# A change to a kernel

A Trainium2 kernel in raw Bass. Each change is traced through the code before it is run; then its result is given, and at the end why.

## The inputs

From the reference program:

~~~python
kernel_name = 'mk_adaln_d1_jaxref_r8_3c0ce7'
~~~

The reference program's inputs, by name, type and shape:

~~~text
L0_attn_hidden_states: float32 [1, 2048, 256]
L0_attn_in_proj_w: float32 [1024, 256]
L0_attn_conv_w: float32 [512, 1, 4]
L0_attn_conv_b: float32 [512]
L0_attn_x_proj_w: float32 [160, 512]
L0_attn_dt_proj_w: float32 [512, 128]
L0_attn_dt_proj_b: float32 [512]
L0_attn_A_log: float32 [512, 16]
L0_attn_D: float32 [512]
L0_attn_out_proj_w: float32 [256, 512]
L0_ffn_gate_w: float32 [64, 256]
L0_ffn_gu_w: float32 [64, 128, 256]
L0_ffn_dp_w: float32 [64, 256, 64]
L0_ffn_sh_gate_w: float32 [64, 256]
L0_ffn_sh_up_w: float32 [64, 256]
L0_ffn_sh_down_w: float32 [256, 64]
L0_ffn_sh_gate1_w: float32 [1, 256]
L0_c: float32 [1, 256]
L0_wmod: float32 [256, 1536]
~~~

## The kernel

This version passes the check below. Parts that the changes do not touch are left out, as marked.

~~~python
from contextlib import ExitStack
import concourse.bass as bass
from concourse import mybir
P = 128
def adaln_mamba_moe(nc, x_in, in_proj, conv_w, conv_b, x_proj, dt_proj, dt_b, a_log, d_skip,
                    out_proj, router, pair_w, cond, wmod, out):
    fp32 = mybir.dt.float32
    bf16 = mybir.dt.bfloat16
    i32 = mybir.dt.int32
    ALU = mybir.AluOpType
    ACT = mybir.ActivationFunctionType
    AX = mybir.AxisListType
    L, H = x_in.shape
    KH = H // P
    DB = conv_b.shape[1]
    TAPS = conv_w.shape[2]
    N = a_log.shape[2]
    R = dt_proj.shape[0]
    E = router.shape[2] - 1
    PAIRS = pair_w.shape[0]
    T = 512
    CH = L // T
    TT = T // P
    EPS = 1e-5
    BODIES = 8
    SLOTS = 4
    HALVES = 2
    LAST_BODIES = 3
# ... lines 29 to 33 left out
    QUARTERS = SLOTS * BODIES
# ... lines 35 to 37 left out
    PIECES = KH + DB + 2 + DB
    ROUND = PIECES + DB
    TINY = 2.0 ** -7
    FREE = 1
    ctx = ExitStack()
    with ctx:
        def sb(name, shape, dt=fp32):
            return ctx.enter_context(nc.sbuf_tensor(name, shape, dt))
        def sem(name):
            return ctx.enter_context(nc.semaphore(name))
        w_in = sb("w_in", [P, KH, 2 * DB * P])
        w_conv = sb("w_conv", [P, DB, TAPS])
        b_conv = sb("b_conv", [P, DB])
        w_xp = sb("w_xp", [P, DB, R + 2 * N])
        w_dt = sb("w_dt", [R, DB * P])
        b_dt = sb("b_dt", [P, DB])
        a_neg = sb("a_neg", [P, DB, N])
# ... lines 55 to 57 left out
        ident = sb("ident", [P, P])
# ... lines 59 to 63 left out
        root_bias = sb("root_bias", [P, 1])
        mod_col = sb("mod_col", [P, 6 * KH])
# ... lines 66 to 68 left out
        x_tok = [sb(f"x_tok{i}", [P, TT, H]) for i in range(2)]
        x_norm = sb("x_norm", [P, TT, H])
# ... lines 71 to 76 left out
        h_attn = sb("h_attn", [P, KH, T])
        h_moe = sb("h_moe", [P, KH, T])
        u_raw = sb("u_raw", [P, DB, TAPS - 1 + T])
# ... lines 80 to 84 left out
        dt_low = sb("dt_low", [R, T])
        bc_low = sb("bc_low", [2 * N, T])
        tmp_a = sb("tmp_a", [P, DB, T])
        tmp_b = sb("tmp_b", [P, DB, T])
        tmp_c = sb("tmp_c", [P, DB, T])
        small_e = x_norm[:, 0:2, :].rearrange("p t h -> p (t h)").bitcast(mybir.dt.uint8) \
# ... lines 91 to 113 left out
        w_tok = sb("w_tok", [P, TT, E + 2])
# ... lines 115 to 117 left out
        bank = [ctx.enter_context(nc.psum_tensor(f"bank{i}", [P, T], fp32)) for i in range(8)]
        gate_ps, up_ps, out_ps = bank[0:2], bank[2], bank[4:6]
        b_ps = bank[3]
# ... lines 121 to 123 left out
            return ((p - 1) * (BODIES - 1) - 1 + i) * HALVES + hf + 1
        def da_banks(p, i):
            return 2 if p == 0 or isinstance(i, int) and i == 0 else 1
        def da_bank(p, i, e):
            if da_banks(p, i) == 1 or e == 0:
# ... lines 129 to 137 stand in the diff
        def reads(done):
            c, rest = divmod(done, ROUND)
            return c * (PIECES - DB) + min(rest, KH) + max(min(rest, PIECES) - KH - DB, 0)
        def pieces_in_flight(index):
            return 1 if index < ROUND + PIECES or index % ROUND > PIECES else 0
        logits_ps, w_ps = bank[3], bank[5]
        out_t_ps = (bank[0], bank[2])
        cond_in = sem("cond_in")
        conv_in = sem("conv_in")
        weights_in = sem("weights_in")
        waits_passed = sem("waits_passed")
        ident_ready = sem("ident_ready")
        dve_setup = sem("dve_setup")
        dve_setup_steps = sem("dve_setup_steps")
# ... lines 152 to 156 left out
        a_ready = sem("a_ready")
        x_arrived = sem("x_arrived")
# ... lines 159 to 161 left out
        xn_ready = sem("xn_ready")
        xn2_ready = sem("xn2_ready")
        xn2T_ready = sem("xn2T_ready")
        piece_ready = sem("piece_ready")
        piece_read = sem("piece_read")
        z_ready = sem("z_ready")
        z_read = sem("z_read")
        hist_saved = sem("hist_saved")
        u_raw_ready = sem("u_raw_ready")
        tap_ready = sem("tap_ready")
        conv_ready = sem("conv_ready")
        u_th_ready = sem("u_th_ready")
        u_ready = sem("u_ready")
        y_started = sem("y_started")
        bc_written = sem("bc_written")
        abs_ready = sem("abs_ready")
# ... lines 178 to 183 stand in the diff
        c_arrived = [sem(f"c_arrived{i}") for i in range(HALVES)]
        b_ps_ready = sem("b_ps_ready")
        dbu_shared = sem("dbu_shared")
        dbu_done = [sem(f"dbu_done{i}") for i in range(HALVES)]
        da_ready = sem("da_ready")
# ... lines 189 to 222 left out
        SA, CA, GA, SB, CB, GB = range(6)
# ... lines 224 to 227 left out
        NLOAD = 16 * (KH + 7)
        def is_shared(j):
            return isinstance(j, int) and j == PAIRS - 1
        def rows_of(j):
            return slice(0, SH) if is_shared(j) else slice(0, P)
        def at_quarters(eng, p, quarter, piece):
            first = BODIES if p < CH - 1 else LAST_BODIES
            for k in range(first * SLOTS):
                quarter(k // SLOTS, k % SLOTS)
                piece(k)
            if first < BODIES:
                with eng.Fori(first, BODIES) as i:
                    for c in range(SLOTS):
                        quarter(i, c)
# ... lines 242 to 251 stand in the diff
                sp.dma_start(dst[:], src).then_inc(weights_in, 16)
            for k in range(KH):
                sp.dma_start(wmod_sb(k)[:, 2 * H:], wmod[:, k, 2 * H:]).then_inc(weights_in, 16)
            for dst, src in [(w_out, out_proj), (w_rt, router)]:
                sp.dma_start(dst[:], src).then_inc(weights_in, 16)
            def load_x(c):
                if c >= 2:
                    sp.wait_ge(x_free, (c - 1) * (TT // 2))
# ... lines 260 to 266 stand in the diff
                sp.dma_start(b_rep[:, hf, :], bc_dram[p % 2][bass.ds(i * HALVES + hf, 1), :].to_broadcast([P, T])) \
                    .then_inc(b_arrived[hf], 16)
            def load_c(p, i, hf):
                wait_alone(sp, prod_done[hf], (i + p * BODIES) * SLOTS + FREE)
                sp.dma_start(c_repl[:, hf, :],
                             bc_dram[p % 2][bass.ds(i * HALVES + hf + N, 1), :].to_broadcast([P, T])) \
                    .then_inc(c_arrived[hf], 16)
            def load_gate_up(m, j, s):
                if not isinstance(j, int) or j >= SLOTS:
                    sp.wait_ge(up_ready, j - SLOTS + m * PAIRS + 1)
                elif m > 0:
                    sp.wait_ge(up_ready, m * PAIRS - (SLOTS - j) % SLOTS)
                sp.dma_start(w_gu[:, s, :], pair_w[bass.ds(j, 1), :, 0:GU].rearrange("a p n -> (a p) n")) \
                    .then_inc(gu_arrived[s], 16)
            def load_down(m, j, s, before):
                wait_alone(sp, pair_done[s], m * LOADS[s] + before + FREE)
# ... lines 283 to 289 left out
            def store(m):
                sp.wait_ge(out_ready, (m + 1) * (TT // 2))
# ... lines 292 to 294 left out
            for p in range(CH + 1):
# ... lines 296 to 299 left out
                if scan:
                    sp.wait_ge(bc_written, 16 * (p + 1))
                def quarter(i, c):
                    if scan and c % 2 == 0:
                        load_b(p, i, c // 2)
                    if moe and isinstance(i, int) and i == 1 and c == 0:
                        sp.wait_ge(w_written, 16 * (m + 1))
# ... lines 307 to 340 left out
            sp.wait_ge(stored, 16 * CH + FREE)
            sp.wait_ge(w_written, 16 * CH)
            sp.wait_ge(bc_written, 16 * CH)
        @block.gpsimd
        def _(pool):
            for signal in prod_done + carry_saved:
                pool.sem_inc(signal, FREE)
            nc.gpsimd.memset(ident[:], 0.0).then_inc(ident_ready, 1)
# ... lines 349 to 351 left out
            def make_dtu(p):
# ... lines 353 to 355 left out
                for half in range(2):
                    blocks = slice(2 * half, 2 * half + 2)
# ... lines 358 to 360 left out
            def quarter(p, i, c):
# ... lines 362 to 366 left out
                for e in range(2):
                    d = 2 * r + e
                    pool.wait_ge(scan_done, g * 2 * SLOTS + 2 * c + e + 1 + 2 * FREE)
                    nc.gpsimd.tensor_tensor(prod[:, r, e, :], states[:, hf, d, :], c_repl[:, hf, :],
                                            ALU.mult).then_inc(prod_done[hf], 1)
# ... lines 372 to 374 left out
                    if p > 0:
                        pool.wait_ge(y_started, p)
                        pool.wait_ge(prod_done[hf], g * SLOTS + d + 1 + FREE)
                        nc.gpsimd.tensor_tensor(y[:, d, :], y[:, d, :], prod[:, r, e, :],
                                                ALU.add).then_inc(acc_done, 1)
# ... lines 380 to 401 left out
        def _(sca):
            sca.wait_ge(cond_in, 16 * (KH + 1))
            nc.scalar.activation(c_th[:], c_col[:], ACT.Tanh, scale=0.5).then_inc(silu_c_th, 1)
            sca.wait_ge(dve_setup, 1)
            def modulate(dst, ps, cj, sj, k, done):
                nc.scalar.activation(dst[:, k, :], ps[:], ACT.Identity, bias=col(sj, k), scale=col(cj, k)) \
                    .then_inc(done, 1)
            def gate_piece(p, k):
                if 1 <= k < 1 + DB:
                    b = k - 1
                    index = p * ROUND + PIECES + b
                    if b == 0:
                        sca.wait_ge(dt_ready, (p + 1) * 2)
                        if p > 0:
                            sca.wait_ge(attn_ready, p * (TT // 2))
                    sca.wait_ge(piece_ready, index + 1)
                    nc.scalar.activation(tmp_c[:, b, :], piece_bank(index)[:], ACT.Tanh, scale=0.5) \
                        .then_inc(z_ready, 1)
            def pre_piece(c, k):
                first = c * ROUND
                for b in range(DB):
                    _, tap_slot, _, tanh_slot, _ = conv_slots(c, b)
                    ps = piece_bank(first + KH + b)
                    if k == tanh_slot:
                        sca.wait_ge(conv_ready, c * DB + b + 1)
                        nc.scalar.activation(tmp_b[:, b, :], ps[:], ACT.Tanh).then_inc(u_th_ready, 1)
                for b in range(DB):
                    _, tap_slot, _, tanh_slot, _ = conv_slots(c, b)
                    ps = piece_bank(first + KH + b)
                    if k == tap_slot:
                        sca.wait_ge(piece_ready, first + KH + b + 1)
                        sca.wait_ge(hist_saved, c + 1)
                        nc.scalar.activation(u_raw[:, b, TAPS - 1:], ps[:], ACT.Copy).then_inc(u_raw_ready, 1)
                        sca.wait_ge(u_raw_ready, c * DB + b + 1)
                        nc.scalar.activation(ps[:], ps[:], ACT.Identity, bias=b_conv[:, b:b + 1],
                                             scale=w_conv[:, b, TAPS - 1:TAPS]).then_inc(tap_ready, 1)
                if 6 <= k < 6 + KH:
                    index = first + k - 6
                    sca.wait_ge(piece_ready, index + 1)
                    modulate(h_attn, piece_bank(index), CA, SA, k - 6, piece_read)
                elif k == 18:
                    index = first + KH + DB
                    sca.wait_ge(piece_ready, index + 1)
                    nc.scalar.activation(dt_low[:], piece_bank(index)[:], ACT.Copy).then_inc(piece_read, 1)
                elif 20 <= k < 20 + DB:
                    b = k - 20
                    index = first + KH + DB + 1 + b
                    sca.wait_ge(piece_ready, index + 1)
                    nc.scalar.activation(tmp_a[:, b, :], piece_bank(index)[:], ACT.Abs,
# ... lines 451 to 457 stand in the diff
                                         bias=root_bias[:]).then_inc(series_ready, 1)
                elif k == 24:
                    index = first + PIECES - 1
                    if c > 0:
                        sca.wait_ge(bc_written, 16 * c)
                    sca.wait_ge(piece_ready, index + 1)
                    nc.scalar.activation(bc_low[:], piece_bank(index)[0:2 * N, :], ACT.Copy) \
                        .then_inc(piece_read, 1)
                elif k == LOGS:
                    for half in range(2):
                        blocks = slice(2 * half, 2 * half + 2)
                        nc.scalar.activation(tmp_b[:, blocks, :], tmp_a[:, blocks, :], ACT.Ln, bias=1.0) \
                            .then_inc(log_ready, 1)
            def decay(p, i, c, e):
                unit = (i + p * BODIES) * 2 * SLOTS + 2 * c + e
                d = 2 * (c % 2) + e
                sca.wait_ge(scan_done, unit - da_banks(p, i) + 1 + 2 * FREE)
                nc.scalar.activation(da_bank(p, i, e)[:], dt[p % 2][:, d, :], ACT.Exp,
                                     scale=a_neg[:, d, bass.ds(i * HALVES + c // 2, 1)]).then_inc(da_ready, 1)
            def copy_b(p, i, hf):
                g = i + p * BODIES
                sca.wait_ge(b_arrived[hf], (g + 1) * 16)
                sca.wait_ge(dbu_done[1 - hf], (g + hf) * 2 + FREE)
                nc.scalar.activation(b_ps[:], b_rep[:, hf, :], ACT.Copy).then_inc(b_ps_ready, 1)
            def pair_tanh(m, j, q):
                sca.wait_ge(inter_ready, j + m * PAIRS - 1 + 2 * FREE)
                sca.wait_ge(up_ready if is_shared(j) else gate_ready, j + m * PAIRS + 1)
                rows = rows_of(j)
                nc.scalar.activation(act[rows, q, :], gate_ps[q][rows, :], ACT.Tanh, scale=0.5).then_inc(th_ready, 1)
            def outputs(m):
                for k in range(KH):
                    sca.wait_ge(o_ready, m * KH + k + 1)
                    nc.scalar.activation(o_fm[:, k, :], out_ps[k][:], ACT.Copy,
                                         scale=gb_col[:, k:k + 1]).then_inc(ofm_ready, 1)
            def router(p, k):
                if k == 0:
                    sca.wait_ge(negmax_ready, p + 1)
                    for t in range(TT):
                        nc.scalar.activation(e_val[:, t, :], logits[:, t, 0:E], ACT.Exp,
                                             bias=neg_max[:, t:t + 1])
                    nc.scalar.activation(sh_th[:], logits[:, :, E:E + 1], ACT.Tanh, scale=0.5) \
                        .then_inc(e_val_ready, 1)
                elif k == 2:
                    sca.wait_ge(wT_ready, p + 1)
                    if p > 0:
                        sca.wait_ge(w_written, 16 * p)
# ... lines 504 to 514 stand in the diff
                m = p - 1
                def quarter(i, c):
# ... lines 517 to 522 stand in the diff
                    if scan:
                        decay(p, i, c, 1)
                def piece(k):
                    if scan and moe and k == 0:
                        sca.wait_ge(gated, p)
                        for b in range(DB):
                            last = nc.scalar.activation(y[:, b, :], u[:, b, :], ACT.Copy,
                                                        scale=d_sk[:, b:b + 1])
                        last.then_inc(y_started, 1)
                    if moe:
                        router(m, k)
                    if scan:
                        gate_piece(p, k)
# ... lines 536 to 542 stand in the diff
                if not moe:
                    pre_piece(1, LOGS)
                if moe:
                    for j in range(PAIRS - LATE, PAIRS):
                        pair_tanh(m, j, j % 2)
                if scan:
                    for k in range(KH):
                        sca.wait_ge(xn2T_ready, p * KH + k + 1)
                        modulate(h_moe, bank[6 + k], CB, SB, k, moe_ready)
# ... lines 552 to 554 left out
        def _(dve):
            v = nc.vector
            def steps(counted, base):
                count = [base]
                def step(ins):
                    ins.then_inc(counted, 1)
                    count[0] += 1
# ... lines 562 to 564 left out
            step, sync = steps(dve_setup_steps, 0)
            pre_step, pre_sync = steps(dve_pre, 0)
            post_step, post_sync = steps(dve_post, 0)
            def norm_stats(step, sync, src):
                for t in range(TT):
                    step(v.bn_stats(stats[:, t, :], src[:, t, :]))
                sync()
                for t in range(TT):
                    step(v.bn_aggr(mean_var[:, t, :], stats[:, t, :]))
                sync()
            def norm_root(step, sync):
                step(v.tensor_scalar(var_eps[:], mean_var[:, :, 1], EPS, None, ALU.add))
                sync()
                step(v.tensor_scalar(newton[:].bitcast(i32), var_eps[:].bitcast(i32), 1, None,
                                     ALU.arith_shift_right))
                sync()
                step(v.tensor_scalar(rstd[:].bitcast(i32), newton[:].bitcast(i32), -1.0, float(0x5F3759DF),
                                     ALU.mult, ALU.add))
                sync()
                for _ in range(3):
                    step(v.tensor_tensor(newton[:], rstd[:], rstd[:], ALU.mult))
                    sync()
                    step(v.scalar_tensor_tensor(newton[:], newton[:], -0.5, var_eps[:], ALU.mult, ALU.mult))
                    sync()
                    step(v.scalar_tensor_tensor(rstd[:], newton[:], 1.5, rstd[:], ALU.add, ALU.mult))
                    sync()
            def norm_apply(src, ready):
                for t in range(TT):
                    last = v.tensor_scalar(x_norm[:, t, :], src[:, t, :], mean_var[:, t, 0:1], rstd[:, t:t + 1],
                                           ALU.subtract, ALU.mult)
                last.then_inc(ready, 1)
            def setup():
                for signal in dbu_done:
                    dve.sem_inc(signal, FREE)
                dve.sem_inc(scan_done, 2 * FREE)
                dve.sem_inc(inter_ready, 2 * FREE)
                v.memset(zeros_bf[:], 0.0).then_inc(zeros_ready, 1)
# ... lines 602 to 607 stand in the diff
                sync()
                step(v.tensor_scalar(c_col[:], c_col[:], 0.5, None, ALU.mult))
                sync()
                for k in range(KH):
                    last = v.tensor_scalar(c_rep[:, k, :], ones[:], c_col[:, k:k + 1], None, ALU.mult)
                last.then_inc(silu_c_rep, 1)
            def setup_attention():
                dve.wait_ge(mod_ready, 1)
                v.tensor_copy(mod_col[:, SA * KH:SA * KH + KH], gate_ps[0][:, SA * KH:SA * KH + KH])
                step(v.tensor_scalar(mod_col[:, CA * KH:CA * KH + KH], gate_ps[0][:, CA * KH:CA * KH + KH],
                                     1.0, None, ALU.add))
                sync()
                dve.wait_ge(conv_in, 16 * 3)
                step(v.tensor_scalar(w_conv[:], w_conv[:], 0.5, None, ALU.mult))
                step(v.tensor_scalar(b_conv[:], b_conv[:], 0.5, None, ALU.mult))
# ... lines 623 to 636 stand in the diff
                step(v.tensor_scalar(mod_col[:, CB * KH:CB * KH + KH], mod_col[:, CB * KH:CB * KH + KH],
                                     1.0, None, ALU.add))
                g_col = mod_col[:, GB * KH:GB * KH + KH]
                for g, tmp, dst in ((ga_row[:], ga_tmp, ga_row[:]), (g_col, gb_tmp[:], gb_col[:])):
                    step(v.tensor_scalar(tmp, g, 0.0, 2.0, ALU.is_ge, ALU.mult))
                    sync()
                    step(v.scalar_tensor_tensor(dst, g, -1.0, g, ALU.mult, ALU.max))
                    sync()
                    step(v.tensor_scalar(dst, dst, 0.25, None, ALU.max))
                    sync()
                    step(v.scalar_tensor_tensor(dst, tmp, -1.0, dst, ALU.add, ALU.mult))
                sync()
                dve.sem_inc(setup_done, 1)
# ... lines 650 to 656 left out
            def pre_piece(c, k):
                x = x_tok[c % 2]
                dtc = dt[c % 2]
                if k == 1:
                    v.tensor_copy(u_raw[:, :, 0:TAPS - 1], u_raw[:, :, T:T + TAPS - 1]).then_inc(hist_saved, 1)
                elif k == 2:
                    dve.wait_ge(x_arrived, (c + 1) * 16)
# ... lines 664 to 668 left out
                for b in range(DB):
                    _, _, conv_slot, _, u_slot = conv_slots(c, b)
                    ps = piece_bank(c * ROUND + KH + b)
                    if k == u_slot:
                        dve.wait_ge(u_th_ready, c * DB + b + 1)
                        v.scalar_tensor_tensor(u[:, b, :], tmp_b[:, b, :], 1.0, ps[:], ALU.add, ALU.mult) \
                            .then_inc(u_ready, 1)
                for b in range(DB):
                    _, _, conv_slot, _, u_slot = conv_slots(c, b)
                    ps = piece_bank(c * ROUND + KH + b)
                    if k == conv_slot:
                        dve.wait_ge(tap_ready, c * DB + b + 1)
                        for tap in range(TAPS - 1):
                            ins = v.scalar_tensor_tensor(ps[:], u_raw[:, b, tap:tap + T], w_conv[:, b, tap:tap + 1],
                                                         ps[:], ALU.mult, ALU.add)
                            if tap < TAPS - 2:
                                pre_step(ins)
# ... lines 686 to 698 stand in the diff
                                                    tmp_a[:, blocks, :], ALU.add, ALU.mult))
                if 27 <= k < 31:
                    half = (k - 27) // 2
                    blocks = slice(2 * half, 2 * half + 2)
                    if k in (27, 29):
                        dve.wait_ge(log_ready, c * 2 + half + 1)
                        pre_sync()
                        pre_step(v.copy_predicated(tmp_b[:, blocks, :], small_e[:, blocks, :], series[:, blocks, :]))
                    else:
                        pre_sync()
                        v.scalar_tensor_tensor(dtc[:, blocks, :], dtc[:, blocks, :], 0.0, tmp_b[:, blocks, :],
                                               ALU.max, ALU.add).then_inc(dt_ready, 1)
# ... lines 711 to 741 left out
            def pair_gate(m, j, q):
                dve.wait_ge(th_ready, j + m * PAIRS + 1)
                rows = rows_of(j)
                v.scalar_tensor_tensor(act[rows, q, :], act[rows, q, :], 1.0, gate_ps[q][rows, :], ALU.add, ALU.mult) \
                    .then_inc(act_ready, 1)
            def pair_up(m, j, q):
                dve.wait_ge(up_ready, j + m * PAIRS + 1)
                dve.wait_ge(act_ready, j + m * PAIRS + 1)
                rows = rows_of(j)
                up = gate_ps[q][SH:2 * SH, :] if is_shared(j) else up_ps[:]
                v.tensor_tensor(gate_ps[q][rows, :], act[rows, q, :], up, ALU.mult).then_inc(product_ready, 1)
            def pair_weigh(m, j, s, arrivals):
# ... lines 754 to 758 left out
                rows = rows_of(j)
                v.tensor_tensor(inter[rows, q, :], gate_ps[q][rows, :], w_rep[rows, s, :], ALU.mult).then_inc(inter_ready, 1)
            def finish(m):
                x = x_mid[m % 2]
                for k in range(TT // 2):
                    dve.wait_ge(oT_ready, m * (TT // 2) + k + 1)
# ... lines 765 to 767 left out
            def gating(p):
                if p == 0:
                    for r in range(2):
                        dve.wait_ge(summed[r], QUARTERS // 2 + FREE)
                else:
                    dve.wait_ge(acc_done, p * QUARTERS * 2)
# ... lines 774 to 777 left out
            def residual(p):
# ... lines 779 to 781 left out
                for k in range(TT // 2):
                    tiles = slice(2 * k, 2 * k + 2)
                    dve.wait_ge(attn_ready, p * (TT // 2) + k + 1)
# ... lines 785 to 789 left out
                    dve.wait_ge(x_free, p * (TT // 2) + k + 1)
# ... lines 791 to 798 left out
            def router(p, k):
                if k == 0:
# ... lines 801 to 807 left out
                    v.tensor_scalar(neg_max[:], top8[:, :, 0], -1.0, None, ALU.mult).then_inc(negmax_ready, 1)
# ... lines 809 to 812 left out
                elif k == 1:
# ... lines 814 to 818 left out
                    post_step(v.tensor_reduce(e_sum[:], e_val, AX.X, ALU.add))
                    post_sync()
                    post_step(v.reciprocal(e_sum[:], e_sum[:]))
                    post_sync()
                    for t in range(TT):
                        last = v.tensor_scalar(w_tok[:, t, 0:E], e_val[:, t, :], e_sum[:, t:t + 1], 0.5,
                                               ALU.mult, ALU.mult)
                    last.then_inc(wtok_ready, 1)
            def late_pair(m, j):
# ... lines 828 to 840 stand in the diff
                def quarter(i, c):
                    pair = moe and not (isinstance(i, int) and i == 0)
                    j = (i - 1) * SLOTS + c
                    if scan:
                        inputs(p, i, c)
                        if not moe and (i > 0 or c > 0):
# ... lines 847 to 887 left out
        def _(pe):
            mm = nc.tensor.matmul
            def setup():
# ... lines 891 to 896 left out
                modulation(SA, GA).then_inc(mod_ready, 1)
                keep_busy(bank[7], 8)
                pe.wait_ge(ident_ready, 2)
            def keep_busy(ps, count):
                for _ in range(count):
                    mm(ps[:], zeros_bf[:, 0:P], zeros_bf[:], start=True, stop=True)
            def modulation(first, end):
                for j in range(first * KH, end * KH):
                    for k in range(KH):
# ... lines 906 to 915 stand in the diff
                last.then_inc(mod_ready, 1)
            def piece_free(index):
                done = index - pieces_in_flight(index)
                if done <= 0:
                    return
                c, last = divmod(done - 1, ROUND)
                if KH <= last < KH + DB:
                    pe.wait_ge(u_ready, c * DB + last - KH + 1)
                elif last >= PIECES:
                    pe.wait_ge(z_read, c * DB + last - PIECES + 1)
                else:
                    pe.wait_ge(piece_read, reads(done))
            def in_proj_piece(index, b):
# ... lines 929 to 932 left out
                last.then_inc(piece_ready, 1)
# ... lines 934 to 936 left out
            def pre_piece(c, k):
                first = c * ROUND
                if 5 <= k < 5 + KH:
                    kh = k - 5
                    index = first + kh
                    piece_free(index)
                    pe.wait_ge(xn_ready, c + 1)
                    for t in range(TT):
                        last = nc.tensor.transpose(piece_bank(index)[:, t * P:(t + 1) * P],
                                                   x_norm[:, t, kh * P:(kh + 1) * P], ident[:])
                    last.then_inc(piece_ready, 1)
                for b in range(DB):
                    if k == conv_slots(c, b)[0]:
                        if b == 0:
                            pe.wait_ge(piece_read, reads(first + KH))
                            pe.wait_ge(conv_in, 16 * 3)
                        in_proj_piece(first + KH + b, b)
                if k in (17, 23):
                    index = first + (KH + DB if k == 17 else PIECES - 1)
                    piece_free(index)
                    rows = slice(0, R) if k == 17 else slice(R, R + 2 * N)
                    dst = piece_bank(index)[:] if k == 17 else piece_bank(index)[0:2 * N, :]
                    for b in range(DB):
                        pe.wait_ge(u_ready, c * DB + b + 1)
                        last = mm(dst, w_xp[:, b, rows], u[:, b, :], start=(b == 0), stop=(b == DB - 1))
                    last.then_inc(piece_ready, 1)
                elif 19 <= k < 19 + DB:
                    b = k - 19
                    index = first + KH + DB + 1 + b
                    piece_free(index)
                    pe.wait_ge(piece_read, reads(first + KH + DB + 1))
                    mm(piece_bank(index)[:], w_dt[:, b * P:(b + 1) * P], dt_low[:], start=True, stop=True) \
                        .then_inc(piece_ready, 1)
# ... lines 970 to 998 left out
            def down(m, j, s, arrivals):
                stop = is_shared(j)
                rows = rows_of(j)
# ... lines 1002 to 1046 left out
            def router_logits(p):
                pe.wait_ge(moe_ready, (p + 1) * KH)
                for t in range(TT):
                    for kh in range(KH):
                        last = mm(logits_ps[:, t * (E + 1):(t + 1) * (E + 1)],
                                  h_moe[:, kh, t * P:(t + 1) * P], w_rt[:, kh, :],
                                  start=(kh == 0), stop=(kh == KH - 1))
                last.then_inc(logits_ready, 1)
            def router(p, k):
                if k == 2:
                    pe.wait_ge(wtok_ready, p + 1)
                    for t in range(TT):
                        last = nc.tensor.transpose(w_ps[0:E + 2, t * P:(t + 1) * P], w_tok[:, t, :], ident[:])
                    last.then_inc(wT_ready, 1)
            def late_down(m, j):
                down(m, j, j % SLOTS, j // SLOTS + 1)
# ... lines 1063 to 1074 stand in the diff
                scan, moe = p < CH, p > 0
                m = p - 1
                def quarter(i, c):
                    if moe and not (isinstance(i, int) and i == 0):
                        t = (c + 1) % SLOTS
                        gate(m, (i - 1) * SLOTS + c + 1, t, i + (1 if t == 0 else 0))
# ... lines 1081 to 1083 left out
                def piece(k):
                    if moe:
                        if m >= 1 and k == 0:
                            out_transposes(m - 1)
                        if k == 2:
                            if m >= 1:
                                pe.wait_ge(out_ready, m * (TT // 2))
# ... lines 1091 to 1137 left out
def kernel(**inputs):
# ... lines 1139 to 1142 left out
    def rows(a):
# ... lines 1144 to 1182 left out
~~~

## The check

Each version is built for the chip and then run in the instruction-level simulator with its race detector on. The run must end, and the outputs must be finite and agree with the reference within bounds. A version can fail by a data race, a semaphore race, a deadlock, NaN or inf, wrong values, a read of memory that it has not written, or a refusal by the build. The simulator fills memory that was never written with NaN and refuses most reads of bytes that still belong to an earlier tile.

## Change 1, to the kernel above

~~~diff
--- before.py
+++ after.py
@@ -129,9 +129,12 @@
                 return bank[6]
             return bank[7] if p == 0 else bank[1]
         def conv_slots(c, b):
-            return (8 + b, 9 + b, 10 + b, 11 + b, 12 + b) if c == 0 else \
-                (8 + 2 * b, 9 + 2 * b, 9 + 2 * b, 10 + 2 * b, 10 + 2 * b)
+            return 8 + 2 * b, 9 + 2 * b, 9 + 2 * b, 10 + 2 * b, 10 + 2 * b
         def piece_bank(index):
+            if index < PIECES:
+                b = (index - KH) % DB if index < KH + DB else index - KH - DB - 1
+                return bank[(6, 7, 2, 3)[b]] if KH <= index < KH + DB or KH + DB < index < PIECES - 1 \
+                    else bank[5 if index in (1, PIECES - 1) else 4]
             if index < ROUND + PIECES:
                 return bank[4 + index % 2]
             return bank[4] if index % ROUND >= PIECES and index % 2 else bank[7]
@@ -178,6 +181,7 @@
         series_ready = sem("series_ready")
         e_ready = sem("e_ready")
         log_ready = sem("log_ready")
+        dt_based = sem("dt_based")
         dt_ready = sem("dt_ready")
         dtu_ready = sem("dtu_ready")
         b_arrived = [sem(f"b_arrived{i}") for i in range(HALVES)]
@@ -242,10 +246,10 @@
         @block.sync
         def _(sp):
             sp.sem_inc(stored, FREE)
+            sp.dma_start(x_tok[0][:], x_in[0:T, :].rearrange("(t p) h -> p t h", p=P)).then_inc(x_arrived, 16)
             sp.dma_start(c_col[:], cond).then_inc(cond_in, 16)
             for k in range(KH):
                 sp.dma_start(wmod_sb(k)[:, 0:2 * H], wmod[:, k, 0:2 * H]).then_inc(cond_in, 16)
-            sp.dma_start(x_tok[0][:], x_in[0:T, :].rearrange("(t p) h -> p t h", p=P)).then_inc(x_arrived, 16)
             for dst, src in [(w_conv, conv_w), (b_conv, conv_b), (w_in, in_proj)]:
                 sp.dma_start(dst[:], src).then_inc(conv_in, 16)
             for dst, src in [(w_xp, x_proj), (w_dt, dt_proj), (b_dt, dt_b), (a_neg, a_log), (d_sk, d_skip)]:
@@ -260,7 +264,7 @@
                 sp.dma_start(x_tok[c % 2][:], x_in[bass.ts(c, T), :].rearrange("(t p) h -> p t h", p=P)) \
                     .then_inc(x_arrived, 16)
             def write_bc(c):
-                sp.wait_ge(piece_read, reads(c * ROUND + PIECES))
+                sp.wait_ge(piece_read, KH + 2 if c == 0 else reads(c * ROUND + PIECES))
                 sp.dma_start(bc_dram[c % 2], bc_low[:]).then_inc(bc_written, 16)
             def load_b(p, i, hf):
                 wait_alone(sp, dbu_done[hf], (i + p * BODIES) * 2 + FREE)
@@ -451,7 +455,7 @@
                                          bias=b_dt[:, b:b + 1]).then_inc(abs_ready, 1)
                     nc.scalar.activation(dt[c % 2][:, b, :], piece_bank(index)[:], ACT.Identity,
                                          bias=b_dt[:, b:b + 1]).then_inc(piece_read, 1)
-                    sca.wait_ge(abs_ready, c * DB + b + 1)
+                    sca.wait_ge(abs_ready, (c - 1) * DB + b + 1)
                     nc.scalar.activation(tmp_a[:, b, :], tmp_a[:, b, :], ACT.Exp, scale=-1.0).then_inc(e_ready, 1)
                     sca.wait_ge(e_ready, c * DB + b + 1)
                     nc.scalar.activation(tmp_c[:, b, :], tmp_a[:, b, :], ACT.Square, scale=3.0 ** -0.5,
@@ -504,11 +508,48 @@
                     nc.scalar.activation(w_fm[:], w_ps[0:E + 2, :], ACT.Copy).then_inc(w_fm_ready, 1)
                     sca.wait_ge(w_fm_ready, p + 1)
                     sca.dma_start(w_dram[p % 2], w_fm[:]).then_inc(w_written, 16)
-            for k in range(QUARTERS):
-                if k == 16:
-                    sca.wait_ge(weights_in, NLOAD)
-                    nc.scalar.activation(a_neg[:], a_neg[:], ACT.Exp).then_inc(a_ready, 1)
-                pre_piece(0, k)
+            def first_chunk():
+                def take_conv(b):
+                    ps = piece_bank(KH + b)
+                    sca.wait_ge(piece_ready, KH + b + 1)
+                    if b == 0:
+                        sca.wait_ge(hist_saved, 1)
+                    nc.scalar.activation(u_raw[:, b, TAPS - 1:], ps[:], ACT.Copy).then_inc(u_raw_ready, 1)
+                    sca.wait_ge(u_raw_ready, b + 1)
+                    nc.scalar.activation(ps[:], ps[:], ACT.Identity, bias=b_conv[:, b:b + 1],
+                                         scale=w_conv[:, b, TAPS - 1:TAPS]).then_inc(tap_ready, 1)
+                def tanh_u(b):
+                    sca.wait_ge(conv_ready, b + 1)
+                    nc.scalar.activation(tmp_b[:, b, :], piece_bank(KH + b)[:], ACT.Tanh).then_inc(u_th_ready, 1)
+                for kh in range(KH):
+                    sca.wait_ge(piece_ready, kh + 1)
+                    modulate(h_attn, piece_bank(kh), CA, SA, kh, piece_read)
+                take_conv(0)
+                take_conv(1)
+                sca.wait_ge(weights_in, NLOAD)
+                nc.scalar.activation(a_neg[:], a_neg[:], ACT.Exp).then_inc(a_ready, 1)
+                for b in range(2, DB):
+                    tanh_u(b - 2)
+                    take_conv(b)
+                tanh_u(DB - 2)
+                tanh_u(DB - 1)
+                sca.wait_ge(piece_ready, KH + DB + 1)
+                nc.scalar.activation(dt_low[:], piece_bank(KH + DB)[:], ACT.Copy).then_inc(piece_read, 1)
+                sca.wait_ge(piece_ready, KH + DB + 2)
+                nc.scalar.activation(bc_low[:], piece_bank(PIECES - 1)[0:2 * N, :], ACT.Copy).then_inc(piece_read, 1)
+                for b in range(DB):
+                    sca.wait_ge(piece_ready, KH + DB + 2 + b + 1)
+                    nc.scalar.activation(tmp_a[:, b, :], piece_bank(KH + DB + 1 + b)[:], ACT.Abs,
+                                         bias=b_dt[:, b:b + 1]).then_inc(piece_read, 1)
+                    sca.wait_ge(piece_read, KH + 2 + b + 1)
+                    nc.scalar.activation(tmp_a[:, b, :], tmp_a[:, b, :], ACT.Exp, scale=-1.0).then_inc(e_ready, 1)
+                sca.wait_ge(e_ready, DB)
+                nc.scalar.activation(tmp_b[:, 0:2, :], tmp_a[:, 0:2, :], ACT.Ln, bias=1.0).then_inc(log_ready, 1)
+                for b in range(2, DB):
+                    nc.scalar.activation(tmp_c[:, b, :], tmp_a[:, b, :], ACT.Square, scale=3.0 ** -0.5,
+                                         bias=root_bias[:]).then_inc(series_ready, 1)
+                nc.scalar.activation(tmp_b[:, 2:4, :], tmp_a[:, 2:4, :], ACT.Ln, bias=1.0).then_inc(log_ready, 1)
+            first_chunk()
             sca.wait_ge(setup_done, 1)
             for p in range(CH + 1):
                 scan, moe = p < CH, p > 0
@@ -517,6 +558,8 @@
                     if scan and c % 2 == 0 and b_in_psum(p, i):
                         copy_b(p, i, c // 2)
                     if scan:
+                        if p == 0 and i == 0 and c == 1:
+                            sca.wait_ge(dt_ready, 2)
                         decay(p, i, c, 0)
                     if moe and not (isinstance(i, int) and i == 0):
                         pair_tanh(m, (i - 1) * SLOTS + c, c % 2)
@@ -536,7 +579,7 @@
                     if p + 1 < CH and (moe or k != LOGS + 1):
                         pre_piece(p + 1, k - 1)
                 if scan:
-                    sca.wait_ge(dt_ready, (p + 1) * 2)
+                    sca.wait_ge(dt_ready, (p + 1) * 2 if p > 0 else 1)
                     if moe:
                         sca.wait_ge(moe_ready, p * KH)
                 at_quarters(sca, p, quarter, piece)
@@ -602,6 +645,7 @@
                 step(v.memset(carry[:], 0.0))
                 step(v.memset(u_raw[:, :, T:T + TAPS - 1], 0.0))
                 step(v.memset(root_bias[:], -(3.0 ** 0.5) / 4.0))
+                step(v.memset(w_tok[:], 0.0))
                 step(v.memset(ones[:], 1.0))
                 dve.wait_ge(silu_c_th, 1)
                 step(v.scalar_tensor_tensor(c_col[:], c_th[:], 1.0, c_col[:], ALU.add, ALU.mult))
@@ -623,14 +667,13 @@
                 sync()
                 dve.sem_inc(dve_setup, 1)
             def setup_rest():
-                step(v.memset(w_tok[:], 0.0))
                 dve.wait_ge(a_ready, 1)
                 dve.wait_ge(ident_ready, 2)
                 for b in range(DB):
                     step(v.tensor_scalar(d_diag[:, b, :], ident[:], d_sk[:, b:b + 1], None, ALU.mult))
                 step(v.tensor_scalar(a_neg[:], a_neg[:], -1.0, None, ALU.mult))
                 dve.wait_ge(mod_ready, 2)
-                step(v.tensor_copy(mod_col[:, GA * KH:], gate_ps[0][:, GA * KH:6 * KH]))
+                step(v.tensor_copy(mod_col[:, SB * KH:], gate_ps[0][:, SB * KH:6 * KH]))
                 step(v.tensor_copy(ga_row[:, 0, :], gate_ps[1][:, 0:H]))
                 step(v.tensor_copy(ga_row[:, 1, :], gate_ps[1][:, 0:H]))
                 sync()
@@ -686,13 +729,12 @@
                                 pre_sync()
                             else:
                                 ins.then_inc(conv_ready, 1)
-                series, at = (tmp_c, 24) if c == 0 else (tmp_a, 26)
+                series, at = tmp_a, 26
                 if k in (at, at + 1):
                     half = k - at
                     blocks = slice(2 * half, 2 * half + 2)
-                    dve.wait_ge(series_ready, c * DB + 2 * half + 2)
-                    if c > 0:
-                        dve.wait_ge(log_ready, c * 2 + half + 1)
+                    dve.wait_ge(series_ready, c * DB + 2 * half)
+                    dve.wait_ge(log_ready, c * 2 + half + 1)
                     pre_step(v.tensor_scalar(small_e[:, blocks, :], tmp_a[:, blocks, :], TINY, None, ALU.is_lt))
                     pre_sync()
                     pre_step(v.scalar_tensor_tensor(series[:, blocks, :], tmp_c[:, blocks, :], 13.0 / 16.0,
@@ -828,13 +870,71 @@
                 pair_gate(m, j, j % 2)
                 pair_up(m, j, j % 2)
                 pair_weigh(m, j, j % SLOTS, j // SLOTS + 1)
+            def first_chunk():
+                def conv(b):
+                    dve.wait_ge(tap_ready, b + 1)
+                    ps = piece_bank(KH + b)
+                    for tap in range(TAPS - 1):
+                        ins = v.scalar_tensor_tensor(ps[:], u_raw[:, b, tap:tap + T], w_conv[:, b, tap:tap + 1],
+                                                     ps[:], ALU.mult, ALU.add)
+                        if tap < TAPS - 2:
+                            pre_step(ins)
+                            pre_sync()
+                        else:
+                            ins.then_inc(conv_ready, 1)
+                def silu(b):
+                    dve.wait_ge(u_th_ready, b + 1)
+                    v.scalar_tensor_tensor(u[:, b, :], tmp_b[:, b, :], 1.0, piece_bank(KH + b)[:], ALU.add, ALU.mult) \
+                        .then_inc(u_ready, 1)
+                def base(b):
+                    dve.wait_ge(piece_ready, KH + DB + 2 + b + 1)
+                    v.tensor_scalar(dt[0][:, b, :], piece_bank(KH + DB + 1 + b)[:], b_dt[:, b:b + 1], 0.0,
+                                    ALU.add, ALU.max).then_inc(dt_based, 1)
+                def softplus(half, log):
+                    blocks = slice(2 * half, 2 * half + 2)
+                    dve.wait_ge(log_ready, log)
+                    pre_sync()
+                    pre_step(v.copy_predicated(tmp_b[:, blocks, :], small_e[:, blocks, :], tmp_c[:, blocks, :]))
+                    dve.wait_ge(dt_based, 2 * half + 2)
+                    pre_sync()
+                    v.tensor_tensor(dt[0][:, blocks, :], dt[0][:, blocks, :], tmp_b[:, blocks, :], ALU.add) \
+                        .then_inc(dt_ready, 1)
+                dve.wait_ge(dve_setup_steps, 4)
+                v.tensor_copy(u_raw[:, :, 0:TAPS - 1], u_raw[:, :, T:T + TAPS - 1]).then_inc(hist_saved, 1)
+                dve.wait_ge(x_arrived, 16)
+                norm_stats(pre_step, pre_sync, x_tok[0])
+                norm_root(pre_step, pre_sync)
+                norm_apply(x_tok[0], xn_ready)
+                setup_attention()
+                conv(0)
+                conv(1)
+                for b in range(2, DB):
+                    silu(b - 2)
+                    conv(b)
+                silu(DB - 2)
+                silu(DB - 1)
+                setup_rest()
+                base(0)
+                base(1)
+                first, second = slice(0, 2), slice(2, 4)
+                dve.wait_ge(e_ready, 2)
+                pre_step(v.tensor_scalar(small_e[:, first, :], tmp_a[:, first, :], TINY, None, ALU.is_lt))
+                pre_step(v.tensor_scalar(tmp_c[:, first, :], tmp_a[:, first, :], 1.0 / 3.0, -0.5, ALU.mult, ALU.add))
+                pre_sync()
+                pre_step(v.tensor_tensor(tmp_c[:, first, :], tmp_c[:, first, :], tmp_a[:, first, :], ALU.mult))
+                pre_sync()
+                pre_step(v.scalar_tensor_tensor(tmp_c[:, first, :], tmp_c[:, first, :], 1.0, tmp_a[:, first, :],
+                                                ALU.add, ALU.mult))
+                base(2)
+                base(3)
+                softplus(0, 1)
+                dve.wait_ge(series_ready, 2)
+                pre_step(v.tensor_scalar(small_e[:, second, :], tmp_a[:, second, :], TINY, None, ALU.is_lt))
+                pre_step(v.scalar_tensor_tensor(tmp_c[:, second, :], tmp_c[:, second, :], 13.0 / 16.0,
+                                                tmp_a[:, second, :], ALU.add, ALU.mult))
+                softplus(1, 2)
             setup()
-            for k in range(QUARTERS):
-                pre_piece(0, k)
-                if k == 4:
-                    setup_attention()
-                elif k == 16:
-                    setup_rest()
+            first_chunk()
             for p in range(CH + 1):
                 scan, moe = p < CH, p > 0
                 m = p - 1
@@ -906,10 +1006,8 @@
                         last = mm(gate_ps[0][:, j:j + 1], wmod_sb(k)[:, j * P:(j + 1) * P], c_rep[:, k, 0:1],
                                   start=(k == 0), stop=(k == KH - 1))
                 return last
-            def modulation_rest():
-                pe.wait_ge(weights_in, NLOAD)
-                pe.wait_ge(dve_setup, 1)
-                modulation(GA, 6)
+            def modulation_rows():
+                modulation(GB, 6)
                 for k in range(KH):
                     last = mm(gate_ps[1][:, 0:H], c_rep[:, k, :], wmod_sb(k)[:, GA * H:(GA + 1) * H],
                               start=(k == 0), stop=(k == KH - 1))
@@ -1063,12 +1161,46 @@
             def late_gate_up(m, j):
                 gate(m, j, j % SLOTS, j // SLOTS + 1)
                 up(m, j, j % SLOTS)
+            def first_chunk():
+                def project(b, rows, dst):
+                    return mm(dst, w_xp[:, b, rows], u[:, b, :], start=(b == 0), stop=(b == DB - 1))
+                for kh in range(KH):
+                    pe.wait_ge(xn_ready, 1)
+                    for t in range(TT):
+                        last = nc.tensor.transpose(piece_bank(kh)[:, t * P:(t + 1) * P],
+                                                   x_norm[:, t, kh * P:(kh + 1) * P], ident[:])
+                    last.then_inc(piece_ready, 1)
+                pe.wait_ge(piece_read, KH)
+                pe.wait_ge(conv_in, 16 * 3)
+                for b in range(DB):
+                    for kh in range(KH):
+                        last = mm(piece_bank(KH + b)[:], w_in[:, kh, b * P:(b + 1) * P], h_attn[:, kh, :],
+                                  start=(kh == 0), stop=(kh == KH - 1))
+                    last.then_inc(piece_ready, 1)
+                pe.wait_ge(weights_in, NLOAD)
+                pe.wait_ge(dve_setup, 1)
+                low, bc = piece_bank(KH + DB)[:], piece_bank(PIECES - 1)[0:2 * N, :]
+                for b in range(DB):
+                    pe.wait_ge(u_ready, b + 1)
+                    low_done = project(b, slice(0, R), low)
+                    if b == DB - 1:
+                        low_done.then_inc(piece_ready, 1)
+                    bc_done = project(b, slice(R, R + 2 * N), bc)
+                    if b == DB - 1:
+                        bc_done.then_inc(piece_ready, 1)
+                    elif b < DB - 2:
+                        modulation(SB + b, SB + b + 1)
+                    else:
+                        modulation_rows()
+                pe.wait_ge(piece_read, KH + 1)
+                for b in range(DB):
+                    mm(piece_bank(KH + DB + 1 + b)[:], w_dt[:, b * P:(b + 1) * P], dt_low[:], start=True, stop=True) \
+                        .then_inc(piece_ready, 1)
             setup()
-            for k in range(QUARTERS):
-                if k == 16:
-                    modulation_rest()
-                pre_piece(0, k)
+            first_chunk()
             pe.wait_ge(setup_done, 1)
+            pe.wait_ge(piece_read, KH + 2 + DB)
+            pe.wait_ge(dt_based, DB)
             for b in range(DB):
                 mm(bank[b][:], d_diag[:, b, :], u[:, b, :], start=True, stop=False, skip_group_check=True)
             for p in range(CH + 1):
~~~

### Trace

1. The diff, hunk by hunk.
- `conv_slots` loses its c == 0 form. `piece_bank` gets a map for index < PIECES.
- `dt_based` is a new semaphore.
- The `x_tok[0]` load moves ahead of the `cond` loads.
- `write_bc(0)` waits for `KH + 2`. The later chunks' `abs_ready` target drops by DB.
- Scalar, vector and tensor queues each get `first_chunk` in place of the slot loop for chunk 0.
- Scalar's wait before the scan becomes `dt_ready` 1 for p = 0, with 2 at i = 0, c = 1.
- The `w_tok` memset moves to `setup`. The `mod_col` copy starts at SB.
- The `series_ready` target drops by 2, and `series, at` is fixed at `tmp_a, 26`.
- `modulation_rest` becomes `modulation_rows`.
- Tensor adds waits on `piece_read` and `dt_based` before the `d_diag` matmuls.

2. Sizes. Slices 0:2 and 2:4 cover the blocks, so DB = 4. `out_ps = bank[4:6]` is indexed by k, so KH = 2 fits. PIECES = 12 and ROUND = 16. Banks by index: 0→4, 1→5, 2..5→6,7,2,3, 6→4, 7..10→6,7,2,3, 11→5.

3. Do the `piece_ready` counts fit the new production order? Tensor makes transposes (1, 2), projections (3..6), low (7), bc (8), then dt (9..12). Scalar waits for 1, 2, then `KH + b + 1` = 3..6, then 7, 8 and `KH + DB + 2 + b + 1` = 9..12. These match.

4. `piece_read`: modulate gives 1, 2, dt_low 3, bc_low 4, Abs 5..8. `write_bc(0)` waits for 4, which is bc_low. Tensor waits 3 before using `dt_low`. `reads(12)` = 2 + 6 = 8, so later chunks start from the same total.

5. Later-chunk targets. `abs_ready` gets nothing in chunk 0, so `(c - 1) * DB + b + 1` fits. `series_ready` gets 2 in chunk 0; for c = 1, half 0 needs 2 + 2 = 4 = `c * DB + 2 * half`. For a middle c = 2, half 1, it needs 2 + 4 + 4 = 10, and the formula gives 10. `e_ready`, `tap_ready`, `conv_ready`, `u_th_ready` and `u_ready` get 4, `log_ready` and `dt_ready` 2.

6. Deadlock between vector and scalar? Vector runs conv 0, conv 1, silu 0, conv 2, silu 1, conv 3, silu 2, silu 3. Scalar runs take 0, take 1, the `a_neg` Exp, tanh 0, take 2, tanh 1, take 3, tanh 2, tanh 3. Silu 0 needs tanh 0, which needs conv 0; conv 2 needs take 2, queued after tanh 0. Nothing points backwards. `setup_rest` needs `mod_ready` 2, issued by tensor after only `u_ready` 3, and vector has finished all silus by then.

7. Does modulation overwrite unread data? Tensor waits `dve_setup` 1 before writing `gate_ps[0]` again, and vector raises it after copying SA and CA. SB, CB and GB are columns 6..11; GA columns are no longer computed, and the copy now starts at `SB * KH`. `ga_row` comes from `gate_ps[1]`. The low and bc groups accumulate in banks 4 and 5 while modulation uses 0 and 1, so no `first_mm` clears an open group.

8. Setup steps: carry, history, root_bias and `w_tok` are the first four; `setup` has also already synchronised, so `wait_ge(dve_setup_steps, 4)` covers the history memset. Scalar waits `hist_saved` before overwriting the tail of `u_raw`.

9. Values. Half 0 computes ((e/3 - 1/2)e + 1)e. Half 1 computes (e²/3 - e/2 + 3/16 + 13/16)e. Both are the third-order series for log(1 + e). `base` gives max(x + b, 0), and the sum is softplus. `dt_based` 2 and 4 cover the base writes that softplus reads; `pre_sync` covers the predicated copy.

10. Buffer reuse. `tmp_b` is overwritten by Ln after tensor waited `u_ready` 4 and raised `piece_ready`. `small_e` overlays `x_norm`, whose transposes finished before `h_attn` was made. `tmp_c` for gate pieces waits `dt_ready` 2.

11. Scan start. `dt_ready` 1 covers blocks 0 and 1, read at c = 0; c = 1 waits 2 before blocks 2 and 3. All four bases precede softplus(0) on vector, so banks 6 and 7 are free when `decay` writes them. Banks 2 and 3 are guarded by `piece_read` 8 and `dt_based` 4 on tensor.

12. Do scalar and vector meet on the dt banks? Scalar: `wait_ge(piece_ready, KH + DB + 2 + b + 1)`, then Abs reads `piece_bank(KH + DB + 1 + b)`. Vector's `base(b)` waits the same `piece_ready` value and reads the same bank: 6, 7, 2, 3 for b = 0..3, over all 128 partitions. For b = 0 both wait for 9 and read bank 6. Before the change both reads (Abs and Identity) stood on the scalar queue.

13. Does another line order the two? `base(0)` and `base(1)` follow `setup_rest`, whose scalar-side wait is only `a_ready`, raised long before Abs. `e_ready` 2 comes after `base(1)`, so it does order Abs 0 and 1 before base 2 and 3 only. For `base(2)` and `base(3)`, scalar's Abs 2 and 3 remain unordered. Scalar never waits on `dt_based`. All four pairs are therefore free to overlap.

14. Are two reads harmless? The Trainium skill's PSUM page says the hardware does not arbitrate; ScalarE and VectorE on one bank and quadrant at once raise a collision, read with read included, and readers mostly get wrong data. It directs guarding by bank × quadrant. Whether this detector counts two reads is not shown by any printed line.

15. Weighing. Counts, lifetimes and formulas close. The one open fault is the unordered Abs and `base` reads on banks 6, 7, 2 and 3, a bank conflict with no semaphore between the engines. The forecast is a data race of the bank-conflict kind, with real doubt because both accesses read.

Verdict before the run: it fails with a data race (chance of passing: 45 in 100).

### Result

The version failed with a data race.

~~~text
PsumBankConflict: PSUM bank conflict (core 0): DVE READ(bank6) and the earlier Activation READ(bank6) both use PSUM bank 6, partitions 0-31, and nothing orders them: the earlier instruction is Activation instruction #19 and engine DVE is only synchronized with Activation instructions through #17.
Prior Instruction I-1943 : ACT Activation wait:S[piece_ready]>=9 out=[dt.float32@tmp_a_set:[[2048, 128], [1, 512]]] in=[dt.float32@bank6_set:[[512, 128], [1, 512]], dt.float32@b_dt_set:[[4, 128], [1, 1]], 1, 0] func=ActivationFunctionType.Abs  update:S[piece_read]++1
Current Instruction I-3401 : DVE TensorScalarPtr wait:S[piece_ready]>=9 out=[dt.float32@dt0_set:[[2048, 128], [1, 512]]] in=[dt.float32@bank6_set:[[512, 128], [1, 512]], dt.float32@b_dt_set:[[4, 128], [1, 1]], 0] op0=AluOpType.add reverse0=False op1=AluOpType.max reverse1=False apply_transpose=False is_tensor_scalar_addr=False is_scalar_tensor_tensor=False is_tensor_tensor_scan=False negate_second_output=False  update:S[dt_based]++1
~~~

## Trying a fix

Steps 12 and 13 found this: the DVE read of bank 6 is `base(0)`, Activation #19 is Abs 0, and both wait only `piece_ready` 9. Abs already signals `piece_read`, at `KH + 2 + b + 1`; `base` must wait for that, which mends all four banks.

~~~diff
--- before.py
+++ after.py
@@ -888,5 +888,5 @@
                         .then_inc(u_ready, 1)
                 def base(b):
-                    dve.wait_ge(piece_ready, KH + DB + 2 + b + 1)
+                    dve.wait_ge(piece_read, KH + 2 + b + 1)
                     v.tensor_scalar(dt[0][:, b, :], piece_bank(KH + DB + 1 + b)[:], b_dt[:, b:b + 1], 0.0,
                                     ALU.add, ALU.max).then_inc(dt_based, 1)
~~~

Counts 5 to 8 of `piece_read` mark Abs 0 to 3, so each `base` follows the other read of its bank, and through that Abs it follows the matmul. Abs waits for nothing that `base` raises, so no cycle forms. Later increments come from the same scalar queue, in order. The remaining risk is a second fault that the first hid, in the left-out lines or the scan start. Chance of passing: 83 in 100.

The patched version passed the check.

The pass confirms that waiting for `piece_read` orders each `base` behind the Abs on its bank in the simulator; the patched version was not run on a chip. The patch cures the fault: the two reads of each bank now come one after the other, Abs first. "`base` must wait for that" is too strong: Abs waiting for `dt_based` at `b + 1` would also order the pairs.

## Why change 1 failed

The deciding rule is the PSUM page's: two engines on one bank and quadrant need an order between them, reads included. A ScalarE read with a VectorE read raised the collision on every measured execute, and the readers mostly got wrong data. Nothing in the unpatched version keeps the two reads apart, so they may overlap on a chip (not run). Before the change, Abs and Identity shared the Activation queue, so no second engine read the piece.

The trace in hindsight. The forecast was right, and steps 12 and 13 decided it. The message settles the doubt in step 14: the detector does count two reads by different engines, which agrees with the PSUM page. Step 13 was also right that `e_ready` 2 comes after `base(1)`, so it cannot protect the first two banks.

To carry over. When a change lets two engines access one PSUM bank in the same quadrant, check that waits put one access after the end of the other, in either direction. A common wait on the producer does not, and on trn2 read against read collides too.
